# A change to a kernel

A Trainium2 kernel in raw Bass. Each change is traced through the code before it is run; then its result is given, and at the end why.

## The inputs

From the reference program:

~~~python
kernel_name = 'mk_sandwich_d1_jaxref_r4_68d77b'
~~~

The reference program's inputs, by name, type and shape:

~~~text
L0_attn_x: float32 [2, 4096, 256]
L0_attn_W_in: float32 [256, 1024]
L0_attn_conv_w: float32 [512, 1, 4]
L0_attn_conv_b: float32 [512]
L0_attn_W_xproj: float32 [512, 48]
L0_attn_W_dt: float32 [16, 512]
L0_attn_b_dt: float32 [512]
L0_attn_A_log: float32 [512, 16]
L0_attn_D_skip: float32 [512]
L0_attn_W_out: float32 [512, 256]
L0_ffn_router: float32 [256, 8]
L0_ffn_experts_gate: float32 [8, 256, 128]
L0_ffn_experts_up: float32 [8, 256, 128]
L0_ffn_experts_down: float32 [8, 128, 256]
L0_ffn_shared_gate: float32 [256, 256]
L0_ffn_shared_up: float32 [256, 256]
L0_ffn_shared_down: float32 [256, 256]
~~~

## The kernel

This version passes the check below. Parts that the changes do not touch are left out, as marked.

~~~python
from contextlib import ExitStack
import concourse.bass as bass
from concourse import mybir
class Stage:
    def __init__(self, sem, per):
        self.sem, self.per = sem, per
    def at(self, chunk, k=None):
        value = chunk * self.per + (self.per if k is None else k)
        return max(value, 0) if isinstance(value, int) else value
def mamba_moe_kernel(nc, x, w_in, conv_w, conv_b, w_xproj, w_dt, b_dt, a_log, d_skip, w_out,
                     router, e_gate, e_up, e_down, s_gate, s_up, s_down, out):
    f32 = mybir.dt.float32
    ALU, ACT, X = mybir.AluOpType, mybir.ActivationFunctionType, mybir.AxisListType.X
    P = 128
    BATCH, LENGTH, DM = x.shape
    DI, TAPS = conv_w.shape[0], conv_w.shape[2]
    NS = a_log.shape[1]
    RANK = w_dt.shape[0]
    E = router.shape[1]
    T = 512
    NT = T // P
    KM = DM // P
    J = DI // P
    SH = s_gate.shape[1] // P
    F = SH + E
    CHUNKS = BATCH * LENGTH // T
# ... lines 27 to 33 stand in the diff
        def ps(name):
            return ctx.enter_context(nc.psum_tensor(name, [P, 512], f32))
        def stage(name, per):
            return Stage(ctx.enter_context(nc.semaphore(name)), per)
        WIN = sb("w_in_sb", [P, KM, 2 * DI])
        WG = sb("w_gate_sb", [P, KM, F, P])
        WU = sb("w_up_sb", [P, KM, F, P])
        WD = sb("w_down_sb", [P, F, DM])
# ... lines 42 to 44 left out
        WR = sb("router_sb", [P, KM, E])
# ... lines 46 to 49 left out
        ANEG = sb("a_neg", [P, J, NS])
        EPST, ONE = sb("eps", [P, 1]), sb("one", [P, 1])
# ... lines 52 to 55 left out
        ZB = sb("z_buf", [P, J, T])
        XN = ZB[:, 0:2, :].rearrange("p j t -> p (j t)").rearrange("p (a d) -> p a d", a=NT)
        XT = ZB[:, 2:4, :]
        SCR = sb("scratch", [P, J, T])
        XIN = sb("xin", [P, J, T + TAPS - 1])
        HALO = sb("halo", [P, BATCH, J, TAPS - 1])
        U = sb("u", [P, J, T])
        TC = sb("tanh_conv", [P, T])
        TZ = sb("tanh_z", [P, T])
        ZC = sb("z_copy", [P, T])
        SZ = sb("silu_z", [P, 2, NT, DI])
        DL = sb("delta", [P, 2, J, T])
        DU = sb("delta_u", [P, J, T])
# ... lines 69 to 84 stand in the diff
        MV = {w: sb(f"mean_var_{w}", [P, NT, 2]) for w in ("xa", "o", "x1", "y")}
        RS = {w: sb(f"rstd_{w}", [P, NT]) for w in ("xa", "o", "x1", "y")}
        MR = {w: sb(f"mean_rstd_{w}", [P, NT]) for w in ("xa", "o", "y")}
        R_SMALL = sb("r_small", [P, 4, NT])
        RMAX, RSUM, RINV, R1 = (R_SMALL[:, i, :] for i in range(4))
        RP = sb("r_prob", [P, NT, E])
        RQ = sb("r_equal", [P, NT, E])
        RM = sb("r_mask", [P, NT, E])
        RL = sb("r_left", [P, NT, E])
# ... lines 94 to 100 stand in the diff
        bb_ld = [stage(f"bb{i}_ld", 16 * NS // 2) for i in range(2)]
        cb_ld = [stage(f"cb{i}_ld", 16 * E // 2) for i in range(2)]
        zeroed, ident_made, consts = stage("zeroed", 0), stage("ident_made", 0), stage("consts", 0)
# ... lines 104 to 112 stand in the diff
        halo, xin, tz = stage("halo_s", 2), stage("xin_s", J), stage("tz_s", 3 * NT)
        x1t, tc, tg, up = stage("x1t_s", KM), stage("tc_s", 2 * J), stage("tg_s", F), stage("up_s", F)
        rex, cff = stage("rex", 1), stage("cff", 1)
        xd, ct = stage("xd_s", 1), stage("ct_s", 1)
        absrelu, zex = stage("absrelu", 2 * J), stage("zex", 2)
        wexp, ln, tap0 = stage("wexp", 2), stage("ln", 1), stage("tap0", J)
        shift = {w: stage(f"shift_{w}", NT if w == "o" else NT + 1) for w in ("xa", "o", "y")}
        stream = {w: stage(f"stream_{w}", NT) for w in ("o", "y")}
        scan, add_c, carry = stage("scan", NS * J), stage("add_c", NS * NT), stage("carry_s", NS)
        stats = {w: stage(f"stats_{w}_s", 2 * NT) for w in ("xa", "o", "x1", "y")}
        norm = {w: stage(f"norm_{w}", NT) for w in ("xa", "x1")}
        resid = {w: stage(f"resid_{w}", NT) for w in ("o", "y")}
        y_gate = stage("y_gate", NT)
        conv, u_s, sz = stage("conv", J * (TAPS - 1)), stage("u_s", J), stage("sz", NT)
        RT_STEPS = 18
        rt = stage("rt", RT_STEPS)
        hid = stage("hid", F)
        corr, lsum, dadd_v = stage("corr", J), stage("lsum", J), stage("dadd_v", 1)
        waited = ctx.enter_context(nc.semaphore("waited"))
        bu = stage("bu", 2 * NS)
        hf = stage("hf", SH + 2 * E)
        dadd, du = stage("dadd", J - 1), stage("du", J)
        def hf_done(k):
            return k + 1 if k < SH else SH + 2 * (k + 1 - SH)
        def up_used(k):
            return k + 1 if k < SH else hf_done(k) - 1
        FS = 5
# ... lines 140 to 158 stand in the diff
            return RING[at % 2]
        def ring_user_before(s, lo, what, k):
            at = next(i for i, use in enumerate(RING_USE) if use[0] == what and use[2] == k)
            back, parity = 0, at % 2
            while lo - back >= -2:
                at -= 1
                if at < 0:
                    at, back = len(RING_USE) - 1, back + 1
                before, part, kb = RING_USE[at]
                if at % 2 == parity and 0 <= lo - back + part < CHUNKS:
                    freed, per = ring_free[before]
                    return freed.sem, freed.at(s - back + part, per * (kb + 1))
            return yd.sem, 0
# ... lines 172 to 182 left out
        def parts(lo):
            return exists(lo), exists(lo - 1), exists(lo + 1)
        def exists(chunk):
            return 0 <= chunk < CHUNKS
        def tokens(dram, batch, index):
            return dram[batch, bass.ds(index * T, T), :].rearrange("(a p) d -> p a d", p=P)
        block = ctx.enter_context(nc.Block())
        @block.sync
        def _(sp):
# ... lines 192 to 204 left out
            for k in range(KM):
                rows = slice(k * P, (k + 1) * P)
                for dst, shared, experts in ((WG, s_gate, e_gate), (WU, s_up, e_up)):
                    ffn_loads.append((dst[:, k, 0:SH, :], shared[rows, :].rearrange("p (g f) -> p g f", g=SH)))
                    ffn_loads.append((dst[:, k, SH:F, :], experts[:, rows, :].rearrange("e p f -> p e f")))
            ffn_loads.append((WD[:, 0:SH, :], s_down.rearrange("(g p) c -> p g c", p=P)))
            ffn_loads.append((WD[:, SH:F, :], e_down.rearrange("e p c -> p e c")))
# ... lines 212 to 215 left out
            sp.wait_ge(zeroed.sem, 1)
            wx = w_xproj.rearrange("(j p) c -> p j c", p=P)
            for row, col in ((ROW_B, RANK), (ROW_DT, 0), (ROW_C, RANK + NS)):
                width = RANK if row == ROW_DT else NS
# ... lines 220 to 224 left out
            def b_row(c, r, n):
                if n < 2:
                    sp.wait_ge(bu.sem, bu.at(c - 1, 2 * (n + NS - 2) + 2))
# ... lines 228 to 231 left out
            def coef_row(c, rc, e, prep):
                if e == 0:
                    sp.wait_ge(cff.sem, cff.at(c))
                if e == 1 and prep:
                    sp.wait_ge(xd.sem, xd.at(c + 2))
                if e >= 2:
                    sp.wait_ge(hf.sem, hf.at(c, hf_done(SH + e - 2)))
                sp.dma_start(CB[:, e % 2, :], over_partitions(XD[ROW_K + e:ROW_K + e + 1, rc, :]))\
                  .then_inc(cb_ld[e % 2].sem, 16)
            def over_partitions(row):
                return row.unsqueeze(1).to_broadcast([1, P, T])
            def body(s, lo, r, half):
                with_scan, ffn, prep = parts(lo)
                for n in range(NS):
                    if exists(lo - 2) and n == 1:
# ... lines 247 to 249 left out
                    if with_scan and n + 2 < NS:
                        b_row(s, r, n + 2)
                    if prep and n + 2 >= NS:
                        if n + 2 == NS and not ffn:
                            sp.wait_ge(xd.sem, xd.at(s + 1))
                        b_row(s + 1, 1 - r, n + 2 - NS)
# ... lines 256 to 260 left out
                    if lo + 2 > 0 and exists(lo + 2) and n == 2:
                        following, transposed = tokens(x, r, half + 1), full["xt"].at(s + 1)
                        sp.wait_ge(full["xt"].sem, transposed)
                        sp.dma_start(XA[:, :, :], following).then_inc(xa_ld.sem, 16)
                    e = n - FS - SH
                    if ffn and 0 <= e < E:
                        coef_row(s - 1, 1 - r, e, prep)
# ... lines 268 to 276 left out
        CONST_LOADS, FFN_LOADS = (7 + 3) * 16, (2 + 4 * KM + 2) * 16
        @block.tensor
        def _(pe):
# ... lines 280 to 282 left out
            def ht_user_before(s, q):
                if q < HTS:
                    last = max(t for t in range(NT * (NS + 1)) if t % HTS == q)
                    return add_c.sem, add_c.at(s - 1, last - NT + 1)
                if q < NT + HTS:
                    return yinit.sem, yinit.at(s, q - HTS + 1)
                return add_c.sem, add_c.at(s, q - HTS - NT + 1)
            def body(s, lo, r):
                with_scan, ffn, prep = parts(lo)
# ... lines 292 to 295 left out
                if with_scan:
                    for a in range(HTS):
                        transpose_du(s, a)
                if ffn:
                    transpose_y(s, lo)
                if with_scan:
                    for a in range(HTS, NT):
                        transpose_du(s, a)
# ... lines 304 to 310 stand in the diff
                        if ffn:
                            ffn_part(s, lo, o, n, at)
                        if prep:
                            prep_part(s, lo, o, n, at)
                        if exists(lo + 2):
                            early_part(s, lo, n, at)
                if with_scan:
                    for a in range(2):
                        transpose_state(s, NS - 1, a)
                if ffn:
                    down_part(s - 1, F - 1)
                if with_scan:
                    for a in range(2, NT):
                        transpose_state(s, NS - 1, a)
                if exists(lo + 2):
                    x_in(s, lo, 1)
            def early_part(s, lo, n, at):
                if (n, at) == (14, 1):
                    pe.wait_ge(norm["xa"].sem, norm["xa"].at(s + 2))
                    for k in range(KM):
                        pe.wait_ge(*ring_user_before(s, lo, "xt", k))
                        for a in range(NT):
                            last = nc.tensor.transpose(ring_bank("xt", k)[:, a * P:(a + 1) * P],
                                                       XA[:, a, k * P:(k + 1) * P], IDN[:, :])
                        last.then_inc(full["xt"].sem, 1)
                if (n, at) == (15, 1):
                    pe.wait_ge(xt.sem, xt.at(s + 2))
                    x_in(s, lo, 0)
            def x_in(s, lo, j):
                pe.wait_ge(*ring_user_before(s, lo, "xin", j))
                for k in range(KM):
                    last = nc.tensor.matmul(ring_bank("xin", j)[:, :], WIN[:, k, j * P:(j + 1) * P],
                                            XT[:, k, :], start=(k == 0), stop=(k == KM - 1))
                last.then_inc(full["xin"].sem, 1)
            def transpose_du(s, a):
                pe.wait_ge(*ht_user_before(s, a))
                for j in range(J):
                    last = nc.tensor.matmul(HT[a % HTS][:, j * P:(j + 1) * P],
# ... lines 349 to 351 left out
            def transpose_state(s, n, a):
                if a == 0:
                    pe.wait_ge(scan.sem, scan.at(s, (n + 1) * J))
                q = NT * (n + 1) + a
                pe.wait_ge(*ht_user_before(s, q))
                for j in range(J):
                    last = nc.tensor.transpose(HT[q % HTS][:, j * P:(j + 1) * P],
                                               H[:, n % 2, j, a * P:(a + 1) * P], IDN[:, :])
                last.then_inc(ht_full.sem, 1)
            def transpose_y(s, lo):
                pe.wait_ge(y_gate.sem, y_gate.at(s - 1))
                for j in range(J):
                    pe.wait_ge(*ring_user_before(s, lo, "yd", j))
                    bank = ring_bank("yd", j)
                    for a in range(NT):
                        last = nc.tensor.transpose(bank[:, a * P:(a + 1) * P],
                                                   YT[:, a, j * P:(j + 1) * P], IDN[:, :])
                    last.then_inc(full["yd"].sem, 1)
# ... lines 370 to 375 left out
            def ffn_part(s, lo, o, n, at):
                c = s - 1
                if (n, at) == (0, 3):
                    pe.wait_ge(yd.sem, yd.at(c))
# ... lines 380 to 386 left out
                if (n, at) == (4, 3):
                    pe.wait_ge(norm["x1"].sem, norm["x1"].at(c))
                    for k in range(KM):
                        pe.wait_ge(*ring_user_before(s, lo, "x1t", k))
                        bank = ring_bank("x1t", k)
                        for a in range(NT):
                            last = nc.tensor.transpose(bank[:, a * P:(a + 1) * P],
                                                       XN[:, a, k * P:(k + 1) * P], IDN[:, :])
                        last.then_inc(full["x1t"].sem, 1)
                if (n, at) == (FS, 1):
                    pe.wait_ge(x1t.sem, x1t.at(c))
                    pe.wait_ge(resid["o"].sem, resid["o"].at(c))
                    for a in range(NT):
                        for k in range(KM):
                            last = nc.tensor.matmul(DN[0][:, a * E:(a + 1) * E],
                                                    X1T[:, k, a * P:(a + 1) * P], WR[:, k, :],
# ... lines 403 to 415 stand in the diff
                        last = nc.tensor.matmul(bank[:, :], WU[:, k, f, :], X1T[:, k, :],
                                                start=(k == 0), stop=(k == KM - 1))
                    last.then_inc(full["up"].sem, 1)
                if (n, at) == (FS + SH, 3):
                    pe.wait_ge(rt.sem, rt.at(c))
                    pe.wait_ge(*ring_user_before(s, lo, "cf", 0))
                    bank = ring_bank("cf", 0)
                    for a in range(NT):
                        last = nc.tensor.matmul(bank[0:E, a * P:(a + 1) * P], COEF[:, a, :],
                                                IDN[:, :], start=True, stop=True)
                    last.then_inc(full["cf"].sem, 1)
            def down_part(c, f):
                pe.wait_ge(hf.sem, hf.at(c, hf_done(f)))
                if f == 0:
                    pe.wait_ge(rt.sem, rt.at(c, 2))
                for a in range(NT):
                    last = nc.tensor.matmul(DN[a // 2][:, (a % 2) * DM:(a % 2 + 1) * DM],
                                            HF[:, a * P:(a + 1) * P], WD[:, f, :],
                                            start=(f == 0 and a % 2 == 0), stop=(f == F - 1),
                                            skip_group_check=True)
                last.then_inc(down.sem, 1)
            def prep_part(s, lo, o, n, at):
                c = s + 1
                def z(a):
                    pe.wait_ge(*ring_user_before(s, lo, "z", a))
                    for k in range(KM):
                        last = nc.tensor.matmul(ring_bank("z", a)[:, :], XT[:, k, a * P:(a + 1) * P],
                                                WIN[:, k, DI:2 * DI], start=(k == 0), stop=(k == KM - 1))
                    last.then_inc(full["z"].sem, 1)
                def delta(j):
                    pe.wait_ge(*ring_user_before(s, lo, "dl", j))
                    nc.tensor.matmul(ring_bank("dl", j)[:, :], WDT[ROW_DT:ROW_DT + RANK, j * P:(j + 1) * P],
                                     XD[ROW_DT:ROW_DT + RANK, o, :], start=True, stop=True)\
                      .then_inc(full["dl"].sem, 1)
                if (n, at) in Z_PE:
                    z(Z_PE.index((n, at)))
                if (n, at) in ((2, 3), (4, 1)):
                    x_in(s, lo, n // 2 + 1)
                if (n, at) in ((7, 3), (8, 1)):
                    if n == 7:
                        pe.wait_ge(*ring_user_before(s, lo, "xd", 0))
                    for j in (0, 1) if n == 7 else (2, 3):
                        pe.wait_ge(u_s.sem, u_s.at(c, j + 1))
                        last = nc.tensor.matmul(ring_bank("xd", 0)[0:XD_ROWS, :], WX[:, j, :], U[:, j, :],
                                                start=(j == 0), stop=(j == J - 1))
                    if n == 8:
                        last.then_inc(full["xd"].sem, 1)
                if (n, at) == (8, 3):
                    pe.wait_ge(xd.sem, xd.at(c))
# ... lines 465 to 469 left out
                if (n, at) == (13, 3):
                    pe.wait_ge(*ring_user_before(s, lo, "ct", 0))
                    for a in range(NT):
                        last = nc.tensor.matmul(ring_bank("ct", 0)[:, a * NS:(a + 1) * NS],
                                                XD[ROW_C:ROW_C + NS, o, a * P:(a + 1) * P],
                                                IDN[ROW_C:ROW_C + NS, ROW_C:ROW_C + NS],
                                                start=True, stop=True)
                    last.then_inc(full["ct"].sem, 1)
            run(pe, body)
        @block.scalar
        def _(act):
# ... lines 481 to 493 stand in the diff
                act.wait_ge(stats[w].sem, stats[w].at(c))
                act.wait_ge(used.sem, used.at(c - 1))
                nc.scalar.activation(RS[w][:, :], MV[w][:, :, 1], ACT.Ln, bias=EPST[:, 0:1])\
                  .then_inc(rstd[w].sem, 1)
                act.wait_ge(rstd[w].sem, rstd[w].at(c, 1))
                nc.scalar.activation(RS[w][:, :], RS[w][:, :], ACT.Exp, scale=-0.5)\
# ... lines 500 to 530 left out
            def body(s, lo, r):
                with_scan, ffn, prep = parts(lo)
                o = 1 - r
                if ffn:
                    y_take(s, lo)
                if with_scan:
                    for a in range(NT):
                        act.wait_ge(ht_full.sem, ht_full.at(s, a + 1))
# ... lines 539 to 552 stand in the diff
                            ffn_part(s, lo, o, n, at)
                        if prep:
                            prep_part(s, lo, o, n, at)
                        if exists(lo + 2):
                            early_part(s, r, n, at)
                if ffn:
                    rsqrt("y", s - 1)
                if exists(lo + 2):
                    x_in(s + 2, 1)
            def early_part(s, r, n, at):
# ... lines 563 to 567 left out
                if (n, at) == (14, 1):
                    for k in range(KM):
                        act.wait_ge(full["xt"].sem, full["xt"].at(c, k + 1))
                        act.wait_ge(dadd.sem, dadd.at(c - 1))
                        act.wait_ge(dadd_v.sem, dadd_v.at(c - 1))
                        nc.scalar.activation(XT[:, k, :], ring_bank("xt", k)[:, :], ACT.Copy)\
                          .then_inc(xt.sem, 1)
                if (n, at) == (15, 0):
                    act.wait_ge(conv.sem, conv.at(c - 1))
                    act.wait_ge(halo.sem, halo.at(c - 1))
                    nc.scalar.activation(XIN[:, :, 0:TAPS - 1], HALO[:, r, :, :], ACT.Copy)\
# ... lines 579 to 581 left out
            def x_in(c, j):
                act.wait_ge(full["xin"].sem, full["xin"].at(c, j + 1))
                act.wait_ge(conv.sem, conv.at(c - 1))
                nc.scalar.activation(XIN[:, j, TAPS - 1:], ring_bank("xin", j)[:, :], ACT.Copy)\
                  .then_inc(xin.sem, 1)
            def y_take(s, lo):
                for j in range(J):
                    act.wait_ge(full["yd"].sem, full["yd"].at(s - 1, j + 1))
                    if parts(lo)[0]:
                        act.wait_ge(lsum.sem, lsum.at(s))
                    nc.scalar.activation(SCR[:, j, :], ring_bank("yd", j)[:, :], ACT.Copy)\
                      .then_inc(yd.sem, 1)
            def ffn_part(s, lo, o, n, at):
# ... lines 595 to 601 left out
                if (n, at) == (4, 3):
                    for k in range(KM):
                        act.wait_ge(full["x1t"].sem, full["x1t"].at(c, k + 1))
                        act.wait_ge(full["up"].sem, full["up"].at(c - 1))
                        nc.scalar.activation(X1T[:, k, :], ring_bank("x1t", k)[:, :], ACT.Copy)\
                          .then_inc(x1t.sem, 1)
                if (n, at) == (FS + 1, 0):
# ... lines 609 to 621 stand in the diff
                    nc.scalar.activation(XD[ROW_K:ROW_K + E, o, :], ring_bank("cf", 0)[0:E, :],
                                         ACT.Copy).then_inc(cff.sem, 1)
            def prep_part(s, lo, o, n, at):
                c = s + 1
                def z(a):
                    act.wait_ge(full["z"].sem, full["z"].at(c, a + 1))
                    act.wait_ge(sz.sem, sz.at(c, a))
                    nc.scalar.activation(TZ[:, :], ring_bank("z", a)[:, :], ACT.Tanh)\
                      .then_inc(tz.sem, 1)
                    nc.scalar.activation(ZC[:, :], ring_bank("z", a)[:, :], ACT.Copy)\
                      .then_inc(tz.sem, 1)
                    act.wait_ge(tz.sem, tz.at(c, 3 * a + 1))
                    nc.scalar.activation(TZ[:, :], TZ[:, :], ACT.Identity, bias=ONE[:, 0:1])\
                      .then_inc(tz.sem, 1)
                def delta(j):
                    act.wait_ge(full["dl"].sem, full["dl"].at(c, j + 1))
                    if j == 0:
                        act.wait_ge(du.sem, du.at(c - 2))
                        act.wait_ge(full["z"].sem, full["z"].at(c))
                        if parts(lo)[1]:
                            act.wait_ge(full["x1t"].sem, full["x1t"].at(s - 1))
                    nc.scalar.activation(ZB[:, j, :], ring_bank("dl", j)[:, :], ACT.Abs,
                                         bias=BDT[:, j:j + 1]).then_inc(absrelu.sem, 1)
                    nc.scalar.activation(DL[:, o, j, :], ring_bank("dl", j)[:, :], ACT.Relu,
                                         bias=BDT[:, j:j + 1]).then_inc(absrelu.sem, 1)
                if (n, at) in Z_ACT:
                    z(Z_ACT.index((n, at)))
                if (n, at) in ((3, 0), (4, 2)):
                    x_in(c, n - 1)
                if (n, at) == (4, 2):
                    act.wait_ge(xin.sem, xin.at(c))
                    nc.scalar.activation(HALO[:, o, :, :], XIN[:, :, T:], ACT.Copy).then_inc(halo.sem, 1)
                if 1 <= n < 1 + J and at == 3:
                    j = n - 1
                    act.wait_ge(xin.sem, xin.at(c, j + 1))
# ... lines 657 to 660 left out
                    nc.scalar.activation(SCR[:, j, :], XIN[:, j, 0:T], ACT.Identity,
                                         bias=CB_[:, j:j + 1], scale=CW[:, j, 0:1])\
                      .then_inc(tap0.sem, 1)
                if (n, at) in TANH_CONV:
# ... lines 665 to 667 left out
                    nc.scalar.activation(TC[:, :], SCR[:, j, :], ACT.Tanh).then_inc(tc.sem, 1)
                    act.wait_ge(tc.sem, tc.at(c, 2 * j + 1))
                    nc.scalar.activation(TC[:, :], TC[:, :], ACT.Identity, bias=ONE[:, 0:1])\
                      .then_inc(tc.sem, 1)
                if (n, at) == (8, 1):
                    act.wait_ge(full["xd"].sem, full["xd"].at(c))
                    for i in range(2):
# ... lines 675 to 684 stand in the diff
                    act.wait_ge(full["ct"].sem, full["ct"].at(c))
# ... lines 686 to 693 stand in the diff
                      .then_inc(zex.sem, 1)
                    act.wait_ge(zex.sem, zex.at(c, h + 1))
# ... lines 696 to 702 stand in the diff
        @block.vector
        def _(dve):
            nc.vector.memset(WX[:, :, :], 0.0)
            nc.vector.memset(HALO[:, :, :, :], 0.0)
            nc.vector.memset(CARRY[:, :, :, :], 0.0)
            nc.vector.memset(ONE[:, :], 1.0)
            nc.vector.memset(EPST[:, :], EPS).then_inc(zeroed.sem, 1)
# ... lines 710 to 712 left out
            nc.vector.tensor_scalar(WIN[:, :, DI:2 * DI], WIN[:, :, DI:2 * DI], 0.5, None, ALU.mult)
            nc.vector.tensor_scalar(CW[:, :, :], CW[:, :, :], 0.5, None, ALU.mult)
            nc.vector.tensor_scalar(CB_[:, :], CB_[:, :], 0.5, None, ALU.mult)
            nc.vector.tensor_scalar(ANEG[:, :, :], ANEG[:, :, :], -1.0, None, ALU.mult)
            for j in range(J):
                last = nc.vector.tensor_scalar(DIAG[:, j, :], IDN[:, :], DSK[:, j:j + 1], None, ALU.mult)
            last.then_inc(consts.sem, 1)
            dve.wait_ge(consts.sem, 1)
            def scan_step(s, r, n, j):
                dve.wait_ge(ex.sem, ex.at(s, n * J + j + 1))
                if j % 2 == 0:
                    dve.wait_ge(bu.sem, bu.at(s, 2 * n + j // 2 + 1))
                if j == 0:
                    if n < 2:
# ... lines 727 to 734 stand in the diff
            def add_state(s, r, n, a):
                dve.wait_ge(ht_full.sem, ht_full.at(s, NT * (n + 1) + a + 1))
                if n == 0:
                    dve.wait_ge(yinit.sem, yinit.at(s, a + 1))
                    dve.wait_ge(ct.sem, ct.at(s))
                else:
                    dve.wait_ge(add_c.sem, add_c.at(s, (n - 1) * NT + a + 1))
                nc.vector.scalar_tensor_tensor(YT[:, a, :], HT[(NT * (n + 1) + a) % HTS][:, :],
                                               CT[:, r, a, n:n + 1], YT[:, a, :],
                                               ALU.mult, ALU.add).then_inc(add_c.sem, 1)
# ... lines 745 to 753 left out
            def add_stream_o(c, a):
                dve.wait_ge(stream["o"].sem, stream["o"].at(c, a + 1))
                nc.vector.scalar_tensor_tensor(XR[:, a, :], dn(a), RS["o"][:, a:a + 1], XR[:, a, :],
                                               ALU.mult, ALU.subtract).then_inc(resid["o"].sem, 1)
            def add_stream_y(c, a):
                dve.wait_ge(rstd["y"].sem, rstd["y"].at(c))
                nc.vector.scalar_tensor_tensor(XR[:, a, :], dn(a), RS["y"][:, a:a + 1], XR[:, a, :],
                                               ALU.mult, ALU.add).then_inc(resid["y"].sem, 1)
            def dn(a):
                return DN[a // 2][:, (a % 2) * DM:(a % 2 + 1) * DM]
            def body(s, lo, r):
                with_scan, ffn, prep = parts(lo)
                if lo == 0:
                    dve.wait_ge(ffn_ld.sem, FFN_LOADS)
                    nc.vector.tensor_scalar(WG[:, :, :, :], WG[:, :, :, :], 0.5, None, ALU.mult)\
                      .then_inc(ffn_consts.sem, 1)
                o = 1 - r
                for n in range(NS):
                    for j in range(J):
                        if with_scan:
                            scan_step(s, r, n, j)
                        side_part(s, lo, o, n, 2 * j)
# ... lines 776 to 785 stand in the diff
                    for a in range(2):
                        add_state(s, r, NS - 1, a)
                if ffn:
                    for a in range(NT):
                        dve.wait_ge(down.sem, down.at(s - 1))
                        moments("y", s - 1, a, dn(a))
                    moments_end("y", s - 1)
                if with_scan:
                    for a in range(2, NT):
                        add_state(s, r, NS - 1, a)
                if with_scan:
                    for a in range(NT):
                        dve.wait_ge(add_c.sem, add_c.at(s, (NS - 1) * NT + a + 1))
                        dve.wait_ge(sz.sem, sz.at(s))
                        nc.vector.tensor_tensor(YT[:, a, :], YT[:, a, :], SZ[:, r, a, :], ALU.mult)\
                          .then_inc(y_gate.sem, 1)
            def over(t):
                return t.unsqueeze(2).to_broadcast([P, NT, E])
            def side_part(s, lo, o, n, pos):
                if exists(lo - 2) and n == 0 and pos >= 8 - NT:
                    add_stream_y(s - 2, pos - (8 - NT))
                if exists(lo - 1):
                    ffn_part(s, lo, o, n, pos)
                if exists(lo + 1):
                    prep_part(s, lo, o, n, pos)
                if exists(lo + 2) and n == 9 and pos % 2 == 0:
                    a = pos // 2
                    dve.wait_ge(xa_ld.sem, xa_ld.at(s + 2))
                    moments("xa", s + 2, a, XA[:, a, :])
                if exists(lo + 2) and (n, pos) == (9, 7):
                    moments_end("xa", s + 2)
            def route(c, i):
# ... lines 818 to 827 left out
                elif i == 2:
                    last = nc.vector.tensor_reduce(RSUM, RP[:, :, :], X, ALU.add)
                elif i == 3:
                    last = nc.vector.reciprocal(RINV, RSUM)
                elif i == 4:
                    last = nc.vector.tensor_tensor(RP[:, :, :], RP[:, :, :], over(RINV), ALU.mult)
# ... lines 834 to 839 left out
                elif i in (7, 13):
                    last = nc.vector.tensor_tensor(RQ[:, :, :], RQ[:, :, :], RANKS[:, :].unsqueeze(1).to_broadcast([P, NT, E]), ALU.mult)
# ... lines 842 to 846 left out
                elif i == 10:
                    last = nc.vector.scalar_tensor_tensor(RL[:, :, :], RM[:, :, :], -4.0, RP[:, :, :],
                                                          ALU.mult, ALU.add)
                elif i == 16:
                    last = nc.vector.tensor_tensor(RM[:, :, :], RM[:, :, :], RQ[:, :, :], ALU.add)
                else:
                    last = nc.vector.tensor_tensor(COEF[:, :, :], RM[:, :, :], RP[:, :, :], ALU.mult)
                last.then_inc(rt.sem, 1)
            def ffn_part(s, lo, o, n, pos):
                c = s - 1
                a = {(1, 6): 0, (1, 7): 2}.get((n, pos))
# ... lines 858 to 861 left out
                if (n, pos) == (2, 0):
                    moments_end("o", c)
                if n == 3 and pos < NT:
                    add_stream_o(c, pos)
                if n == 3 and 2 <= pos < 2 + NT:
                    a = pos - 2
                    dve.wait_ge(resid["o"].sem, resid["o"].at(c, a + 1))
                    moments("x1", c, a, XR[:, a, :])
                if (n, pos) == (3, 6):
                    moments_end("x1", c)
                if n == 4 and 1 <= pos < 1 + NT:
                    a = pos - 1
# ... lines 874 to 877 left out
                    nc.vector.tensor_scalar(XN[:, a, :], XR[:, a, :], MV["x1"][:, a, 0:1],
                                            RS["x1"][:, a:a + 1], ALU.subtract, ALU.mult)\
                      .then_inc(norm["x1"].sem, 1)
                place = 8 * (n - FS - 1) + pos - 3
                if place >= 0:
                    for i in range(2 + 2 * place, min(4 + 2 * place, RT_STEPS)):
                        route(c, i)
# ... lines 885 to 892 stand in the diff
                    route(c, 0)
                    route(c, 1)
            def prep_part(s, lo, o, n, pos):
                c = s + 1
                for j in range(J):
                    if (n, pos) in TAP[j]:
                        k = 1 + TAP[j].index((n, pos))
                        if k == 1:
                            dve.wait_ge(tap0.sem, tap0.at(c, j + 1))
                        else:
                            dve.wait_ge(conv.sem, conv.at(c, (TAPS - 1) * j + k - 1))
# ... lines 904 to 910 stand in the diff
                                                   ALU.add, ALU.subtract).then_inc(corr.sem, 1)
                if (n, pos) == (13, 2):
                    dve.wait_ge(corr.sem, corr.at(c))
                    nc.vector.tensor_tensor(DL[:, o, J - 1, :], DL[:, o, J - 1, :], ZB[:, J - 1, :],
                                            ALU.subtract).then_inc(dadd_v.sem, 1)
                if (n, pos) in LSUM_AT:
                    j = LSUM_AT.index((n, pos))
# ... lines 918 to 922 left out
                    nc.vector.tensor_tensor(DL[:, o, j, :], DL[:, o, j, :], SCR[:, j, :], ALU.add)\
# ... lines 924 to 926 left out
        def _(pool):
            nc.gpsimd.memset(IDN[:, :], 0.0).then_inc(ident_made.sem, 1)
            pool.wait_ge(ident_made.sem, 1)
            nc.gpsimd.affine_select(out=IDN[:, :], in_=IDN[:, :], compare_op=ALU.not_equal, fill=1.0,
                                    base=0, pattern=[[-1, P]], channel_multiplier=1)\
# ... lines 932 to 937 stand in the diff
                    pool.wait_ge(du.sem, du.at(s, 2 * h + 2))
                if n < 2:
                    pool.wait_ge(scan.sem, scan.at(s - 1, (n + NS - 2) * J + 2 * h + 2))
                else:
                    pool.wait_ge(scan.sem, scan.at(s, (n - 2) * J + 2 * h + 2))
                nc.gpsimd.tensor_tensor(BU[:, (2 * n + h) % 4, :, :], DU[:, 2 * h:2 * h + 2, :],
                                        BB[:, n % 2, :].unsqueeze(1).to_broadcast([P, 2, T]),
                                        ALU.mult).then_inc(bu.sem, 1)
            def body(s, lo, r):
                with_scan, ffn, prep = parts(lo)
                o = 1 - r
                for n in range(NS):
                    if with_scan and n + 1 < NS:
                        inflow(s, n + 1, 0)
                    f = n - FS - 1
                    if ffn and 0 <= f < F:
# ... lines 954 to 966 stand in the diff
                    pool.wait_ge(cb_ld[e % 2].sem, cb_ld[e % 2].at(c, 16 * (e // 2 + 1)))
                    nc.gpsimd.tensor_tensor(HF[:, :], HF[:, :], CB[:, e % 2, :], ALU.mult)\
                      .then_inc(hf.sem, 1)
            def prep_part(c, s, o, n):
                if 4 <= n < 4 + J:
# ... lines 972 to 976 left out
                    nc.gpsimd.tensor_tensor(U[:, j, :], TC[:, :], SCR[:, j, :], ALU.mult)\
                      .then_inc(u_s.sem, 1)
                if n in SZ_POOL:
                    a = SZ_POOL.index(n)
                    pool.wait_ge(tz.sem, tz.at(c, 3 * (a + 1)))
                    if a == 0:
# ... lines 983 to 990 stand in the diff
                if n == 15:
                    for j in range(J):
                        pool.wait_ge(lsum.sem, lsum.at(c, j + 1))
                        pool.wait_ge(u_s.sem, u_s.at(c))
                        if j == 0:
                            pool.wait_ge(bu.sem, bu.at(s))
                        nc.gpsimd.tensor_tensor(DU[:, j, :], DL[:, o, j, :], U[:, j, :], ALU.mult)\
# ... lines 998 to 1022 left out
~~~

## The check

Each version is built for the chip and then run in the instruction-level simulator with its race detector on. The run must end, and the outputs must be finite and agree with the reference within bounds. A version can fail by a data race, a semaphore race, a deadlock, NaN or inf, wrong values, a read of memory that it has not written, or a refusal by the build. The simulator fills memory that was never written with NaN and refuses most reads of bytes that still belong to an earlier tile. The race detector takes semaphore waits and drains, with what follows from them, as order. Queue order serves between TensorE's matmuls and transposes, except in the row-tile case below; on another engine it does not order a compute instruction's write after an earlier compute instruction's read, whatever the distance. It also counts as data races, when nothing orders them, two engines on one PSUM bank and 32-partition quadrant, reads included; two matmuls from different row tiles of one tiling mode into one bank and quadrant; and two Pool instructions in which different Q7 cores both read or both write the same 16 partitions, the cores being counted from each operand's start partition. A wait on an engine's compute instruction covers its earlier compute instructions. Most reads of SBUF or PSUM bytes last written under another tensor's name are refused, padding included.

## Change 1, to the kernel above

~~~diff
--- before.py
+++ after.py
@@ -27,7 +27,8 @@
     EPS = 1e-5
     ROW_B, ROW_DT, ROW_C, ROW_K = 0, 32, 64, 96
     XD_ROWS = ROW_C + NS
-    HTS = 3
+    HTS = 2
+    DAS = 2
     with ExitStack() as ctx:
         def sb(name, shape, dt=f32):
             return ctx.enter_context(nc.sbuf_tensor(name, shape, dt))
@@ -69,16 +70,15 @@
         XD = sb("x_dbl", [P, 2, T])
         CT = sb("c_t", [P, 2, NT, NS])
         BB = sb("b_rows", [P, 2, T])
-        DA = sb("d_a", [P, J, T])
         BU = sb("d_bu", [P, 4, 2, T])
         H = sb("h", [P, 2, J, T])
         CARRY = sb("carry", [P, BATCH, NS, J])
         YT = sb("y_t", [P, NT, DI])
         XR = sb("xr", [P, NT, DM])
         X1T = sb("x1_t", [P, KM, T])
-        TG = sb("tanh_gate", [P, T])
+        TG = sb("tanh_gate", [P, 2, T])
         HF = sb("hidden", [P, T])
-        UP = sb("up", [P, T])
+        UP = sb("up", [P, 2, T])
         CB = sb("coef_rows", [P, 2, T])
         ST = {w: sb(f"stats_{w}", [P, NT, 6]) for w in ("xa", "o")}
         ST["x1"] = ST["y"] = ST["o"]
@@ -94,7 +94,7 @@
         COEF = sb("coef", [P, NT, E])
         HT = [ps(f"ht{i}") for i in range(HTS)]
         DN = [ps("dn0"), ps("dn1")]
-        GK = ps("gate_bank")
+        DA = [ps(f"d_a{i}") for i in range(DAS)]
         RING = [ps("ring0"), ps("ring1")]
         const_ld, xa_ld = stage("const_ld", 0), stage("xa_ld", 16)
         xr_ld, out_st = stage("xr_ld", 16), stage("out_st", 16)
@@ -104,9 +104,9 @@
         a_exp, ffn_ld, ffn_consts = stage("a_exp", 0), stage("ffn_ld", 0), stage("ffn_consts", 0)
         ht_full = stage("ht_full", NT * (NS + 1))
         full = {w: stage(f"{w}_full", n) for w, n in dict(
-            yd=J, xt=KM, xin=J, z=NT, x1t=KM, up=F, cf=1, xd=1, ct=1, dl=J).items()}
+            yd=J, xt=KM, xin=J, z=NT, x1t=KM, gt=F, up=F, cf=1, xd=1, ct=1, dl=J).items()}
         o_full, rt_full = stage("o_full", NT), stage("rt_full", 1)
-        gate_full, down = stage("gate_full", F), stage("down", F)
+        down = stage("down", F)
         ex = stage("ex", NS * J)
         yd, yinit, xt = stage("yd", J), stage("yinit", NT), stage("xt", KM)
         rstd = {w: stage(f"rstd_{w}_s", 2) for w in ("xa", "o", "x1", "y")}
@@ -140,19 +140,22 @@
         RING_USE = [("yd", -1, j) for j in range(J)]
         RING_USE += [("z", 1, 0), ("z", 1, 1), ("xin", 1, 2), ("z", 1, 2), ("xin", 1, 3)]
         RING_USE += [("x1t", -1, k) for k in range(KM)]
-        RING_USE += [("up", -1, 0), ("up", -1, 1), ("z", 1, 3)]
-        RING_USE += [("up", -1, 2), ("cf", -1, 0), ("xd", 1, 0)]
-        RING_USE += [("up", -1, 3), ("dl", 1, 0), ("dl", 1, 1), ("dl", 1, 2), ("dl", 1, 3)]
-        RING_USE += [("up", -1, k) for k in range(4, F - 1)] + [("ct", 1, 0)]
-        RING_USE += [("xt", 2, k) for k in range(KM)] + [("up", -1, F - 1), ("xin", 2, 0), ("xin", 2, 1)]
+        RING_USE += [("gt", -1, 0), ("up", -1, 0)]
+        RING_USE += [("z", 1, 3), ("gt", -1, 1), ("up", -1, 1)]
+        RING_USE += [("gt", -1, 2), ("up", -1, 2), ("cf", -1, 0), ("xd", 1, 0)]
+        RING_USE += [("gt", -1, 3), ("up", -1, 3)] + [("dl", 1, j) for j in range(J)]
+        for k in range(4, F - 1):
+            RING_USE += [("gt", -1, k), ("up", -1, k)]
+        RING_USE += [("ct", 1, 0)] + [("xt", 2, k) for k in range(KM)]
+        RING_USE += [("gt", -1, F - 1), ("up", -1, F - 1), ("xin", 2, 0), ("xin", 2, 1)]
         TANH_CONV = ((3, 0), (4, 3), (5, 3), (6, 3))
         TAP = (((2, 2), (2, 4), (2, 6)), ((3, 7), (4, 1), (4, 3)),
                ((5, 1), (5, 3), (5, 5)), ((6, 1), (6, 3), (6, 5)))
-        LSUM_AT = ((12, 2), (12, 6), (13, 6), (14, 6))
+        LSUM_AT = ((13, 3), (13, 7), (14, 4), (14, 6))
         SZ_POOL = (2, 3, 4, 7)
-        Z_PE, Z_ACT = ((1, 3), (2, 1), (3, 2), (6, 3)), ((2, 0), (3, 0), (3, 3), (7, 1))
+        Z_PE, Z_ACT = ((1, 3), (2, 1), (3, 2), (6, 1)), ((2, 0), (3, 0), (3, 3), (6, 2))
         ring_free = {"yd": (yd, 1), "xt": (xt, 1), "xin": (xin, 1), "z": (tz, 3), "x1t": (x1t, 1),
-                     "up": (up, 1), "cf": (cff, 1), "xd": (xd, 1), "ct": (ct, 1),
+                     "gt": (hid, 1), "up": (up, 1), "cf": (cff, 1), "xd": (xd, 1), "ct": (ct, 1),
                      "dl": (absrelu, 2)}
         def ring_bank(what, k):
             at = next(i for i, use in enumerate(RING_USE) if use[0] == what and use[2] == k)
@@ -304,7 +307,7 @@
                 for n in range(NS):
                     for at in range(1, NT):
                         if with_scan and n > 0:
-                            for a in (range(HTS) if at == 1 else (NT - 1,) if at == 2 else ()):
+                            for a in (range(HTS) if at == 1 else (at,)):
                                 transpose_state(s, n - 1, a)
                         if ffn and at == 1 and 0 <= n - FS - 2 < F - 1:
                             down_part(s - 1, n - FS - 2)
@@ -403,13 +406,14 @@
                                                     start=(k == 0), stop=(k == KM - 1))
                     last.then_inc(rt_full.sem, 1)
                 f = n - FS
-                if 0 <= f < F and at == 1:
-                    pe.wait_ge(hid.sem, hid.at(c, f))
+                if 0 <= f < F and at == 2:
+                    pe.wait_ge(*ring_user_before(s, lo, "gt", f))
+                    bank = ring_bank("gt", f)
                     for k in range(KM):
-                        last = nc.tensor.matmul(GK[:, :], WG[:, k, f, :], X1T[:, k, :],
+                        last = nc.tensor.matmul(bank[:, :], WG[:, k, f, :], X1T[:, k, :],
                                                 start=(k == 0), stop=(k == KM - 1))
-                    last.then_inc(gate_full.sem, 1)
-                if 0 <= f < F and at == 2:
+                    last.then_inc(full["gt"].sem, 1)
+                if 0 <= f < F and at == 3:
                     pe.wait_ge(*ring_user_before(s, lo, "up", f))
                     bank = ring_bank("up", f)
                     for k in range(KM):
@@ -481,13 +485,15 @@
             act.wait_ge(const_ld.sem, CONST_LOADS)
             nc.scalar.activation(ANEG[:, :, :], ANEG[:, :, :], ACT.Exp).then_inc(a_exp.sem, 1)
             act.wait_ge(consts.sem, 1)
-            def decay(s, r, n, j):
+            def decay(s, r, i):
+                n, j = i // J, i % J
+                if i < DAS:
+                    act.wait_ge(scan.sem, scan.at(s - 1, NS * J - DAS + i + 1))
+                else:
+                    act.wait_ge(scan.sem, scan.at(s, i - DAS + 1))
                 if n == 0:
-                    act.wait_ge(scan.sem, scan.at(s - 1, (NS - 1) * J + j + 1))
                     act.wait_ge(lsum.sem, lsum.at(s, j + 1))
-                else:
-                    act.wait_ge(scan.sem, scan.at(s, (n - 1) * J + j + 1))
-                nc.scalar.activation(DA[:, j, :], DL[:, r, j, :], ACT.Exp,
+                nc.scalar.activation(DA[i % DAS][:, :], DL[:, r, j, :], ACT.Exp,
                                      scale=ANEG[:, j, n:n + 1]).then_inc(ex.sem, 1)
             def rsqrt(w, c):
                 used = (norm if w in norm else resid)[w]
@@ -539,14 +545,13 @@
                         act.wait_ge(full["yd"].sem, full["yd"].at(s - 1))
                         nc.scalar.activation(YT[:, a, :], HT[a % HTS][:, :], ACT.Copy)\
                           .then_inc(yinit.sem, 1)
-                        if a == 0:
-                            decay(s, r, 1, 0)
                 for n in range(NS):
                     for at in range(J):
-                        if with_scan and n + 1 < NS and (n, at) != (0, 0):
-                            decay(s, r, n + 1, at)
-                        if prep and n + 1 == NS:
-                            decay(s + 1, o, 0, at)
+                        ahead = n * J + at + DAS
+                        if with_scan and ahead < NS * J:
+                            decay(s, r, ahead)
+                        if prep and ahead >= NS * J:
+                            decay(s + 1, o, ahead - NS * J)
                         if exists(lo - 2) and (n, at) == (1, 0):
                             shift_result(s - 2)
                         if ffn:
@@ -609,13 +614,14 @@
                     act.wait_ge(rt.sem, rt.at(c, 2))
                     nc.scalar.activation(RP[:, :, :], RP[:, :, :], ACT.Exp).then_inc(rex.sem, 1)
                 f = n - FS
-                if 0 <= f < F and at == 2:
-                    act.wait_ge(gate_full.sem, gate_full.at(c, f + 1))
-                    act.wait_ge(hf.sem, hf.at(c, up_used(f - 1)))
-                    nc.scalar.activation(TG[:, :], GK[:, :], ACT.Tanh).then_inc(tg.sem, 1)
-                if 0 <= f < F and at == 2:
+                if 0 <= f < F and at == 3:
+                    act.wait_ge(full["gt"].sem, full["gt"].at(c, f + 1))
+                    act.wait_ge(hf.sem, hf.at(c, up_used(f - 2)) if f >= 2 else hf.at(c - 1, up_used(F + f - 2)))
+                    nc.scalar.activation(TG[:, f % 2, :], ring_bank("gt", f)[:, :], ACT.Tanh).then_inc(tg.sem, 1)
+                f = n - FS - 1
+                if 0 <= f < F and at == 0:
                     act.wait_ge(full["up"].sem, full["up"].at(c, f + 1))
-                    nc.scalar.activation(UP[:, :], ring_bank("up", f)[:, :], ACT.Copy)\
+                    nc.scalar.activation(UP[:, f % 2, :], ring_bank("up", f)[:, :], ACT.Copy)\
                       .then_inc(up.sem, 1)
                 if (n, at) == (FS + SH, 3):
                     act.wait_ge(full["cf"].sem, full["cf"].at(c))
@@ -675,10 +681,10 @@
                         act.wait_ge(bb_ld[i].sem, bb_ld[i].at(c - 2))
                     nc.scalar.activation(XD[0:XD_ROWS, o, :], ring_bank("xd", 0)[0:XD_ROWS, :], ACT.Copy)\
                       .then_inc(xd.sem, 1)
-                if (n, at) == (8, 3):
+                if (n, at) == (9, 1):
                     delta(0)
                     delta(1)
-                if (n, at) == (9, 1):
+                if (n, at) == (9, 2):
                     delta(2)
                     delta(3)
                 if (n, at) == (14, 0):
@@ -686,8 +692,8 @@
                     act.wait_ge(add_c.sem, add_c.at(c - 2))
                     nc.scalar.activation(CT[:, o, :, :].rearrange("p a n -> p (a n)"),
                                          ring_bank("ct", 0)[:, 0:NT * NS], ACT.Copy).then_inc(ct.sem, 1)
-                if n == 9 and at in (0, 2):
-                    h = at // 2
+                if n == 10 and at in (0, 1):
+                    h = at
                     blocks = slice(2 * h, 2 * h + 2)
                     act.wait_ge(absrelu.sem, absrelu.at(c, 4 * (h + 1)))
                     nc.scalar.activation(ZB[:, blocks, :], ZB[:, blocks, :], ACT.Exp, scale=-1.0)\
@@ -696,7 +702,7 @@
                     act.wait_ge(u_s.sem, u_s.at(c))
                     nc.scalar.activation(SCR[:, blocks, :], ZB[:, blocks, :], ACT.Identity,
                                          bias=ONE[:, 0:1]).then_inc(wexp.sem, 1)
-                if (n, at) == (10, 3):
+                if (n, at) == (11, 3):
                     act.wait_ge(corr.sem, corr.at(c))
                     nc.scalar.activation(SCR[:, :, :], SCR[:, :, :], ACT.Ln).then_inc(ln.sem, 1)
             run(act, body)
@@ -727,8 +733,8 @@
                         dve.wait_ge(ht_full.sem, ht_full.at(s - 1, NT * (NS + n)))
                     else:
                         dve.wait_ge(ht_full.sem, ht_full.at(s, NT * n))
-                    dve.wait_ge(carry.sem, carry.at(s, n))
-                nc.vector.tensor_tensor_scan(H[:, n % 2, j, :], DA[:, j, :],
+                    dve.wait_ge(carry.sem, carry.at(s - 1, NS - 1) if n == 0 else carry.at(s, n - 1))
+                nc.vector.tensor_tensor_scan(H[:, n % 2, j, :], DA[(n * J + j) % DAS][:, :],
                                              BU[:, (2 * n + j // 2) % 4, j % 2, :],
                                              CARRY[:, r, n, j:j + 1], ALU.mult, ALU.add)\
                   .then_inc(scan.sem, 1)
@@ -776,10 +782,6 @@
                         if with_scan and n > 0:
                             add_state(s, r, n - 1, j)
                         side_part(s, lo, o, n, 2 * j + 1)
-                    if with_scan:
-                        dve.wait_ge(scan.sem, scan.at(s, (n + 1) * J))
-                        nc.vector.tensor_copy(CARRY[:, r, n, :], H[:, n % 2, :, T - 1])\
-                          .then_inc(carry.sem, 1)
                     if ffn:
                         ffn_end(s, lo, n)
                 if with_scan:
@@ -885,8 +887,8 @@
                 f = n - FS - 1
                 if 0 <= f < F and pos == 0:
                     dve.wait_ge(tg.sem, tg.at(c, f + 1))
-                    nc.vector.scalar_tensor_tensor(TG[:, :], TG[:, :], 1.0, GK[:, :],
-                                                   ALU.add, ALU.mult).then_inc(hid.sem, 1)
+                    nc.vector.scalar_tensor_tensor(TG[:, f % 2, :], TG[:, f % 2, :], 1.0,
+                                                   ring_bank("gt", f)[:, :], ALU.add, ALU.mult).then_inc(hid.sem, 1)
             def ffn_end(s, lo, n):
                 c = s - 1
                 if n == FS:
@@ -904,7 +906,7 @@
                         nc.vector.scalar_tensor_tensor(SCR[:, j, :], XIN[:, j, k:k + T],
                                                        CW[:, j, k:k + 1], SCR[:, j, :],
                                                        ALU.mult, ALU.add).then_inc(conv.sem, 1)
-                if n == 10 and pos % 2 == 0:
+                if n == 11 and pos % 2 == 0:
                     j = pos // 2
                     dve.wait_ge(wexp.sem, wexp.at(c, j // 2 + 1))
                     nc.vector.scalar_tensor_tensor(ZB[:, j, :], SCR[:, j, :], -1.0, ZB[:, j, :],
@@ -932,6 +934,7 @@
               .then_inc(ident_made.sem, 1)
             for e in range(E):
                 nc.gpsimd.memset(RANKS[:, e:e + 1], float(E - e)).then_inc(ident_made.sem, 1)
+            pool.wait_ge(zeroed.sem, 1)
             def inflow(s, n, h):
                 pool.wait_ge(bb_ld[n % 2].sem, bb_ld[n % 2].at(s, 16 * (n // 2 + 1)))
                 if n == 0:
@@ -954,13 +957,21 @@
                         hidden(s - 1, f)
                     if with_scan and n + 1 < NS:
                         inflow(s, n + 1, 1)
+                    if n == 0 and exists(lo - 1):
+                        keep_state(s - 1, o, NS - 1)
+                    if n > 0 and with_scan:
+                        keep_state(s, r, n - 1)
                     if prep:
                         prep_part(s + 1, s, o, n)
+            def keep_state(c, r, n):
+                pool.wait_ge(scan.sem, scan.at(c, (n + 1) * J))
+                nc.gpsimd.tensor_tensor(CARRY[:, r, n, :], H[:, n % 2, :, T - 1],
+                                        ONE[:, 0:1].to_broadcast([P, J]), ALU.mult).then_inc(carry.sem, 1)
             def hidden(c, f):
                 pool.wait_ge(hid.sem, hid.at(c, f + 1))
                 pool.wait_ge(up.sem, up.at(c, f + 1))
                 pool.wait_ge(down.sem, down.at(c, f))
-                nc.gpsimd.tensor_tensor(HF[:, :], TG[:, :], UP[:, :], ALU.mult).then_inc(hf.sem, 1)
+                nc.gpsimd.tensor_tensor(HF[:, :], TG[:, f % 2, :], UP[:, f % 2, :], ALU.mult).then_inc(hf.sem, 1)
                 if f >= SH:
                     pool.wait_ge(hf.sem, hf.at(c, hf_done(f) - 1))
                     e = f - SH
@@ -983,8 +994,8 @@
                         pool.wait_ge(y_gate.sem, y_gate.at(s - 1))
                     nc.gpsimd.tensor_tensor(SZ[:, o, a, :], TZ[:, :], ZC[:, :], ALU.mult)\
                       .then_inc(sz.sem, 1)
-                if 10 <= n < 10 + J - 1:
-                    j = n - 10
+                if 11 <= n < 11 + J - 1:
+                    j = n - 11
                     pool.wait_ge(corr.sem, corr.at(c, j + 1))
                     nc.gpsimd.tensor_tensor(DL[:, o, j, :], DL[:, o, j, :], ZB[:, j, :], ALU.subtract)\
                       .then_inc(dadd.sem, 1)
~~~

### Trace

1. Hunks in order.
- HTS goes 3 to 2, and DAS = 2 is new.
- SBUF `d_a` goes. TG and UP get two slots.
- PSUM `gate_bank` becomes two `d_a` banks.
- `full` gains `gt`; `gate_full` goes.
- RING_USE, LSUM_AT, Z_PE, Z_ACT and `ring_free` change.
- State transposes for a=2 and a=3 move to at=2 and at=3.
- Gate matmuls move into the ring at at=2, up at at=3.
- `decay` takes a flat index i and runs two ahead.
- ACT tanh moves to at=3; the UP copy moves to the next n, at 0.
- Deltas, exps and ln move later.
- The scan reads PSUM DA, with a new `carry` wait.
- The carry copy moves from DVE to Pool `keep_state`, with a `zeroed` wait.
- `hid` reads the ring; corr and dadd shift one n.

2. Space and legality. PSUM was 3+2+1+2 = 8 banks and is 2+2+2+2 = 8. SBUF loses 8192 B per partition and gains 4096. The scan has one PSUM input (DA), and so does the `hid` instruction (ring bank). ACT writes fp32 DA, which the Trainium skill's PSUM page allows. Pool `keep_state` touches only H, ONE and CARRY, all SBUF. Legal.

3. Sizes. `XN` and `XT` give KM=2, J=4, NT=4; n=15 appears as the last trip, so NS=16. The ring order (ct at (13,3), xt at (14,1), then the last gt) fits F=10: f=9 falls at n=14 on PE.

4. DA reuse. Can ACT overwrite a bank that DVE still reads? `decay` i waits for scan index i-2, the last user of bank i%2. At i=0, `scan.at(s - 1, NS * J - DAS + i + 1)` is 63, meaning scan 62, bank 0. At i=2 the wait is `scan.at(s, 1)`. DVE waits `ex` n*J+j+1. Both directions are closed. ACT issues i=0,1 at (15,2),(15,3) of the previous body and i=2 at (0,0), so none is missed; i=63 goes out at (15,1).

5. Does the shorter lead deadlock? ACT at flat step g waits scan g, as before. DVE scan k now needs ACT past flat step k-3, so ACT at g may wait on DVE only before scan g+3. Waits: the ln at (11,3) needs corr from DVE (11,0..6); `RP` exp at (6,0) needs `rt` 2 from the end of n=5; tanh conv (5,3) needs taps to (5,5). All lie within reach. On DVE, `hid` at (n,0) needs tanh from ACT (n-1,3), and corr at (11,0) needs wexp from (10,0). Closed.

6. Ring indices: yd 0-3, z/xin 4-8, x1t 9-10, gt0 11, up0 12, z3 13, gt1 14, up1 15, gt2 16, up2 17, cf 18, xd 19, gt3 20, up3 21, dl 22-25, gt4 26 ... up8 35, ct 36, xt 37-38, gt9 39, up9 40, xin 41-42. The length is odd, 43, but `ring_bank` fixes the bank by at%2 and the search matches `at % 2 == parity`, so yd0 waits for index 42. PE issue order agrees: z3 at (6,1) precedes gt1 at (6,2); cf and xd at (7,3) follow up2.

7. The tight trip: cf 18 at PE (7,3) waits gt2's `hid` 3, which DVE issues at (8,0). Does DVE need PE first? Scan (8,0) waits `ht_full` 32, the transposes of state 6, done at PE (7,1..3) before cf. It needs `ex` 33, from ACT (7,2). Tanh f=2 sits at ACT (7,3) before the wait on `full["cf"]`. `bu` for n=8 comes from Pool trip 7, whose `hidden` f=1 needs `hid` 2, `up` 2 and `down` 1, all earlier. The cycle does not form. xd 19 then waits up2's copy, ACT (8,0), which needs only scan (8,0).

8. Later ring trips. dl0 (22) waits `hid` 4 at DVE (9,0); dl1 waits up3's copy at ACT (9,0); dl2 and dl3 wait the deltas at ACT (9,1); gt4 and up4 wait ACT (9,2). The PE calls of `delta` are in left-out lines; the list order matches (8,3),(9,1). ct (36) at (13,3) waits `hid` 9 at DVE (14,0), the same shape as cf. xt0 waits up8 at ACT (14,0), xt1 waits ct there, and xin0 waits `hid` 10 at DVE (15,0). No step waits on its own successor.

9. Gate bank reads. ACT tanh reads gt, DVE reads it after `tg`, and PE reuses the bank after `hid`, so no two engines meet in one bank. The collision the skill's PSUM page warns of is excluded.

10. TG and UP slots. Tanh f waits `up_used(f-2)`; at f=0 it waits `hf.at(c-1, up_used(8))`, that is 15 of 18, the first product of f=8, slot 0. The UP copy of f comes after that tanh on ACT, whose wait covers the same slot's reader. DVE writes TG[f%2] after `tg`, and Pool reads it after `hid`.

11. HT with two banks. q=0 waits `add_c.at(s-1, 63)`, from last=66; the true last user, state 15 a=2, is the 63rd add. q=2 waits yinit 1, q=5 waits yinit 4, q=6 waits add 1. `add_state` indexes (NT*(n+1)+a)%HTS, the same as the writer. a=3 at PE at=3 waits add a=1, DVE (n,1), which needs PE at=1 only. At the body's start du2 waits yinit 1, after y_take, after transpose_y; PE issues transpose_y before du2. Closed.

12. CARRY. Scan n overwrites H[n%2], last read by `keep_state` n-2, which is the (n-1)th of the chunk: `carry.at(s, n-1)`. n=0 waits 15 of s-1 (state 14), n=1 all 16, n=15 waits 14. Pool issues keep of n-2 in trip n-1, after inflow(n,1), so scan n is not starved; state 15 is kept in trip 0 of the next body, before scan 1. The half: chunk s-1 uses o. Chunk s reads CARRY[r] from s-2, covered by these counts. Pool's write follows its `scan` wait, after every scan reading that column. First trip: at(-1,15) clamps to 0, and the memset is ordered for Pool by `zeroed`, which covers ONE too.

13. The removed DVE wait on scan (n+1)*J went with the copy. `keep_state` repeats it; the H rewrite is ordered by `ht_full` and `carry`.

14. Moved tail: corr n=11, dadd at Pool 11-13, lsum at (13,3),(13,7),(14,4),(14,6). First decay of the next chunk at (15,2) waits `lsum`. XT is rewritten at (14,1) after `dadd` and `dadd_v` (13,2). DL[o] rewritten at (9,1): the decays of chunk s-1 finished, since ACT has waited on scans after them. z3's TZ at ACT (6,2) needs `sz` 3 from Pool n=4. Left-out lsum waits cannot be checked, but dadd j precedes each slot.

15. No fault is found. The riskiest new access is Pool reading H's last column while DVE reuses that slot, closed by `carry.at(s, n - 1)`; the next is the cf ring wait on `hid`, closed by tanh preceding the cf copy on ACT. The forecast is a pass, with leftover risk in unseen lines.

Verdict before the run: it passes the check (chance of passing: 82 in 100).

### Result

The version passed the check. It also gave the right result on a Trainium2 chip.

## Why change 1 passed

A near version deadlocked:

~~~text
DeadlockException: Deadlock detected!
simulate(): machine quiescent with 29 timeline(s) still parked — deadlock:
  Core 0: PE waits for ACT, ACT waits for PE.
  The program has branches, so an instruction said to be still to come may never run.
  Core 0: PE is stuck at I-1414 (Matmult, kernel.py:413): absrelu (Sem148) is 20 and must be >= 22. ACT I-5318 (Activation, kernel.py:649) would add 1, but comes 2 instructions after I-5315, where ACT is stuck; 27 more instructions would add to it.
  Core 0: ACT is stuck at I-5315 (EventSemaphore, just before kernel.py:620): gt_full (Sem120) is 4 and must b
~~~

From that version to this one:

~~~diff
--- before.py
+++ after.py
@@ -685,5 +685,5 @@
                     delta(0)
                     delta(1)
-                if (n, at) == (9, 3):
+                if (n, at) == (9, 2):
                     delta(2)
                     delta(3)
~~~

The tightest place is trip n = 9. `RING_USE` puts `dl` 2 at index 24 and `gt` 4 at index 26, the same ring bank. PE therefore issues the `gt` 4 matmuls at (9, 2) only after `absrelu` counts both ACT reads of `dl` 2, 6 in that chunk.

ACT issues tanh for f = 4 at (9, 3), after `act.wait_ge(full["gt"].sem, full["gt"].at(c, f + 1))`. Its body calls `ffn_part` before `prep_part`, so a `delta(2)` placed at (9, 3) would stand behind that wait. With `if (n, at) == (9, 2):` the reads come before it, PE gets its bank, and tanh follows.

The near version used (9, 3) and shows the cycle. PE stuck: `absrelu` is 20 and must be >= 22, that is 2·8 + 4 against 2·8 + 6, so `dl` 0 and 1 were read and `dl` 2 was not. ACT stuck with `gt_full` at 4; the message is cut there, and by the code it needs 5. The missing increment, I-5318, lies after I-5315 on ACT's own queue.

The rule is from the code, and the message confirms it: on one in-order queue, an instruction that frees a bank must precede a wait on that bank's next user.

The trace in hindsight. The forecast was right. Step 8 decided it: "gt4 and up4 wait ACT (9,2)" is the line that separates this version from the deadlocked one, though the step did not spell out that tanh f = 4 at ACT (9,3) waits on `gt` 4. The ring indices (43 uses), `add_c` 63 of last = 66, `hf` 15 of 18 and the `carry` counts 15, 16 and 14 all recount. Steps 8 and 14 rested on left-out lines: the PE calls of `delta` and the waits before the `lsum` adds. The check's pass settles both doubts for the simulator, and the chip run gave the right result.

To carry over. When a buffer moves into a ring shared by two engines, find for each new use the instruction that frees its bank, and check that it stands earlier on its own engine's queue than any wait on that new use.
